# Id-routed gated expert update, then top-two mixture-of-experts feed-forward

A Trainium2 kernel in raw Bass, and a series of changes to it. Each change is traced through the code, then its result is given.

Tokens are grouped by expert into `TILES` row tiles, which the pool queue gathers into a ring of `RING` slots in `x_ring` and scatters to `x1_rows` when they are done. For each tile the vector queue normalises rows into `h`, the tensor queue transposes them and forms two products with that expert's context, and the scalar queue copies rounded high parts and applies Silu. A second phase runs per batch: a softmax gate picks two experts, `hidden` fills the `hid_ps` banks, the scalar queue applies Gelu, `weigh` scales the result, and `output` accumulates into the `o_ps` banks. Large products are split into high and low parts, so most take three matmuls. Counting semaphores, each naming a tile, block or batch, order the queues, and the tail loop from `PREP` to `TILES` overlaps the two phases.

## The inputs

The reference program's inputs, by name, type and shape:

~~~text
x: float32 [4, 512, 512]
itok_BxS_13_99985: int32 [4, 512]
ctx_2048: float32 [4, 512, 512]
g_xattn: float32 [1]
g_ffn: float32 [1]
L0_ffn_gate_W: float32 [6, 512]
L0_ffn_W1: float32 [6, 512, 352]
L0_ffn_b1: float32 [6, 352]
L0_ffn_W2: float32 [6, 352, 512]
L0_ffn_b2: float32 [6, 512]
~~~

## The kernel

This version passes the check below. Parts that the changes do not touch are left out, as marked.

~~~python
from contextlib import ExitStack
import math
import concourse.bass as bass
from concourse import mybir
FP32 = mybir.dt.float32
FP32R = mybir.dt.float32r
BF16 = mybir.dt.bfloat16
FP16 = mybir.dt.float16
I32 = mybir.dt.int32
U32 = mybir.dt.uint32
ALU = mybir.AluOpType
ACT = mybir.ActivationFunctionType
AX_X = mybir.AxisListType.X
P = 128
EPS = 1e-5
VOCAB = 25000
def at_least(engine, sem, value):
    if not (isinstance(value, int) and value <= 0):
        engine.wait_ge(sem, value)
def wait_apart(engine, sem, value, counted):
    engine.wait_ge(sem, value)
    if not isinstance(value, int):
        engine.sem_inc(counted, 1)
class Chain:
    def __init__(self, engine, sem, counted):
        self.engine, self.sem, self.counted, self.at = engine, sem, counted, 0
# ... lines 27 to 35 left out
    def run(self, ins, apart=False):
        self.wait(self.sign(ins), apart)
def flamingo_kernel(nc, x, ids, ctx, g_xattn, g_ffn, gate_w, w1, b1, w2, b2, out):
    B, S, D = x.shape
    E = ctx.shape[0]
    F1 = ctx.shape[1]
    NE, _, F2 = w1.shape
    N = B * S
    KD = D // P
    DS = D + 2
    KF1 = F1 // P
    IDC = N // P
    FIRST_BY_POOL = 3
    FAR = 1024.0
    AFTER_ROWS = E - 1
    WARM = (30, 10, 9, 5)
    TILES = N // P + E - 1
    RING = 7
    AHEAD = 4
    TT = S // P
    EARLY = TT + E - 1
    PREP = TILES - 7
    PAIRED = range(E + 1, TILES)
    LATER = TILES - E
    BY_ACT = (0, 1)
    BY_DVE = tuple(n for n in range(E * KD) if n not in BY_ACT)
    FC = -(-F2 // P)
    MA = F2 - (FC - 1) * P
    MB = P - MA
    LW = F2 - MB - (FC - 1) * P
    TABLES = KD + 2 * FC + 1
    ORDER = (tuple(range(FC)), (0, FC - 1, 1))
    REST = (FC - 1) * P
    W1N = KD * P + KD * REST
    WN = W1N + FC * D
    PARTS = [slice(0, KD * P), slice(KD * P, W1N), slice(W1N, WN)]
    EXPERT_IDS = VOCAB // E
# ... lines 73 to 75 left out
    x1_rows = nc.dram_tensor("x1_scratch", [N + TILES * P, DS], FP32, kind="Internal").ap()
    with ExitStack() as stack:
        def sb(name, shape, dt=FP32):
            return stack.enter_context(nc.sbuf_tensor(name, shape, dt))
        def sem(name):
            return stack.enter_context(nc.semaphore(name))
        banks = [stack.enter_context(nc.psum_tensor(f"bank{i}", [P, 512], FP32)) for i in range(8)]
# ... lines 83 to 99 left out
        CTX = E * KD * F1 * 4
        FIRST = [TT * D * 4, 2 * S * 4, KD * S * 4, KD * S * 4, X1B * 4]
# ... lines 102 to 136 left out
        def h2T_of(b, k):
            place = slice((b % 2) * (KD * S) + k * S, (b % 2) * (KD * S) + (k + 1) * S)
            if b == 0:
                place = slice(k * S, (k + 1) * S)
                return h2T_hi0[:, place], h2T_lo0[:, place]
            return ctx_hi[:, place], ctx_lo[:, place]
# ... lines 143 to 196 left out
        DIGITS = 2
        tile_hot = w_raw[0][:, 0:IDC * DIGITS * LATER // 2].bitcast(FP16).rearrange("p (c g j) -> p c g j", g=DIGITS, j=LATER)
        slot_hot = w_raw[1][:, 0:IDC * P // 2].bitcast(FP16).rearrange("p (c s) -> p c s", s=P)
        FIRST_AT = IDC * P // 2
# ... lines 201 to 264 left out
        w2_here = [sem(f"w2_here{s}") for s in range(2)]
        hi_done = [sem(f"hi_done{s}") for s in range(2)]
        lo_done = [sem(f"lo_done{s}") for s in range(2)]
        hid_done, gelu_done, a2_ready = sem("hid_done"), sem("gelu_done"), sem("a2_ready")
        pair_done, o_done, o_taken, out_stored = sem("pair_done"), sem("o_done"), sem("o_taken"), sem("out_stored")
        pads_made, waited = sem("pads_made"), sem("waited")
        b1_padded, masks_made = sem("b1_padded"), sem("masks_made")
        half_copied, folded = sem("half_copied"), sem("folded")
        tiles_landed, warmed = sem("tiles_landed"), sem("warmed")
        ctx_rest_done, ctx_lo_by_act = sem("ctx_rest_done"), sem("ctx_lo_by_act")
        block = stack.enter_context(nc.Block())
        W1_REST_DMAS, W2_DMAS = (2, 1), (3, 9)
        def b1_of(s, c, rows, e):
            place = (KD + s * FC + c) * NE
            return tables[rows, place:place + NE][:, bass.ds(e, 1)]
        primed = (o_taken, out_stored, gelu_done, a2_ready)
        def wait_primed(engine, sem, value):
            engine.wait_ge(sem, value + 1)
        def wait_pair(engine, b, s):
            if s == 0:
                engine.wait_ge(pair_done, b + 1)
            else:
                engine.wait_ge(o_done, TT * (b + 1))
        @block.sync
        def _(sp):
# ... lines 290 to 300 left out
            def load_experts(b):
# ... lines 302 to 319 left out
                sp.dma_start(blocks[0], w2_blocks(one, 0)).then_inc(w2_here[0], 16)
                sp.dma_start(first[0:MA, last], w2_rows(one, full, F2)).then_inc(w2_here[0], 16)
                sp.dma_start(first[MA:P, last], w2_rows(two, 0, MB)).then_inc(w2_here[0], 16)
                if b > 0:
# ... lines 324 to 332 left out
            def store(b):
                for t in range(TT):
                    wait_apart(sp, o_taken, TT * b + t + 2, waited)
                    sp.dma_start(out.rearrange("b s d -> (b s) d")[bass.ds(b * S + t * P, P), :],
                                 x1_of(b, t * DS, D)).then_inc(out_stored, 16)
            sp.wait_ge(ctxT_done, E * KD)
            sp.wait_ge(tiles_landed, EARLY)
            load_x1(0)
# ... lines 341 to 353 left out
        def _(pool):
# ... lines 355 to 370 left out
            pool.wait_ge(masks_made, 6)
            pool.tensor_tensor(bias_mask[:, 0:2], bias_mask[:, 0:2], bias_mix[:, 0:2], ALU.add).then_inc(masks_made, 1)
            pool.wait_ge(pslot_done, 1)
            for c in range(FIRST_BY_POOL):
                pool.tensor_scalar(slot_hot[:, c, :], col_h[:, :], pslot[:, c:c + 1], None, ALU.is_equal).then_inc(slot_hot_done, 1)
            def gather(j, r):
                pool.indirect_dma_start(x_ring[:, r * DS:r * DS + D], None, x_rows,
                                        bass.IndirectOffsetOnAxis(get_rows[:, j:j + 1], 0)).then_inc(gathered[r], 16)
            def inverse_root(j):
                pool.wait_ge(ve_ready, j + 1)
                pool.tensor_tensor(rstd1[:, :], ve1[:, :], half[:, 0:1],
                                   ALU.pow).then_inc(rstd_ready, 1)
            def scatter(j, r):
# ... lines 384 to 386 left out
                pool.indirect_dma_start(x1_rows, bass.IndirectOffsetOnAxis(put_rows[:, j:j + 1], 0),
                                        x_ring[:, r * DS:(r + 1) * DS], None).then_inc(scattered[r], 16)
            def landed(j):
                pool.wait_ge(scattered[j % RING], 16 * (j // RING) + 16)
                pool.sem_inc(tiles_landed, 1)
# ... lines 392 to 412 left out
            run(pool.tensor_tensor(ahead[:, :], jump[:, 0, :], jump[:, 1, :], ALU.add))
            pool.tensor_tensor(ptile[:, :], own_tile[:, :], ahead[:, :], ALU.add).then_inc(ptile_made, 1)
            inverse_root(E - 1)
            pool.wait_ge(routed, 2)
# ... lines 417 to 422 left out
                paired = j + 2 in PAIRED or j + 3 in PAIRED
                if paired and j + AHEAD < TILES:
                    inverse_root(j + AHEAD)
                scatter(j, j % RING)
                if not paired and j + AHEAD < TILES:
                    inverse_root(j + AHEAD)
                landed(j - 1)
                if j + RING - 1 < TILES:
                    gather(j + RING - 1, (j - 1) % RING)
            landed(TILES - 1)
        @block.vector
        def _(dve):
            chain = Chain(dve, dve_step, waited)
            run = chain.run
            dve.memset(ones_h[:, :], 1.0).then_inc(ones_made, 1)
            dve.memset(ones[:, :], 1.0).then_inc(ones_made, 1)
            dve.wait_ge(iota_made, 3)
            dve.tensor_copy(part[:, :], part_i[:, :]).then_inc(part_made, 1)
            run(dve.tensor_copy(col[:, :], col_i[:, :]))
            dve.wait_ge(part_made, 1)
            dve.tensor_scalar(ident[:, :], col[:, :], part[:, 0:1], None, ALU.is_equal).then_inc(consts_made, 1)
            dve.tensor_scalar(below[:, :], col[:, :], part[:, 0:1], None, ALU.is_gt).then_inc(consts_made, 1)
            dve.tensor_scalar(neg_ident[:, :], col[:, :], part[:, 0:1], -1.0, ALU.is_equal, ALU.mult).then_inc(consts_made, 1)
            dve.wait_ge(ones_made, 2)
            dve.tensor_scalar(early[:, :], ones[:, :], part[:, 0:1], float(S // IDC), ALU.mult, ALU.is_lt).then_inc(consts_made, 1)
            dve.tensor_copy(col_h[:, :], col[:, :]).then_inc(tables_made, 1)
# ... lines 449 to 462 left out
            with nc.allow_low_precision(reason="counts up to the number of columns are exact in bfloat16"):
                dve.tensor_reduce(rowcnt[:, :], member[:, :, :], AX_X, ALU.add).then_inc(rowcnt_done, 1)
            flat = member[:, :, :].rearrange("p e c -> p (e c)")
            run(dve.tensor_tensor_scan(scan0[:, 1:1 + E * IDC], ones[:, 0:E * IDC], flat, 0.0, ALU.mult, ALU.add))
# ... lines 467 to 469 left out
            SHIFT = P.bit_length() - 1
# ... lines 471 to 512 left out
            def rows_statistics(j):
                dve.wait_ge(gathered[j % RING], 16 * (j // RING) + 16)
                run(dve.bn_stats(stats1[:, :], ring_row(j, 0, D)), apart=True)
                run(dve.bn_aggr(mv1[:, :], stats1[:, :]))
                dve.tensor_scalar(ve1[:, :], mv1[:, 1:2], EPS, None, ALU.add).then_inc(ve_ready, 1)
            def add(j, bank):
                dve.wait_ge(y_done, j + 1)
                place = ring_row(j, 0, D)
                dve.scalar_tensor_tensor(place, bank[:, :], tg[:, 0:1], place, ALU.mult, ALU.add).then_inc(y_taken, 1)
            def statistics(j):
                wait_apart(dve, y_taken, j + 1, waited)
                run(dve.bn_stats(stats2[:, :], ring_row(j, 0, D)), apart=True)
                run(dve.bn_aggr(mv2[:, :], stats2[:, :]))
                dve.tensor_tensor(ring_row(j, D, 2), mv2[:, :], eps_row[:, :], ALU.add).then_inc(x1_ready, 1)
            def residual(j, bank=y_ps):
                add(j, bank)
                statistics(j)
            def normalise(j):
                dve.wait_ge(rstd_ready, j + 1)
                at_least(dve, hT_done, j)
                dve.tensor_scalar(h[:, :], ring_row(j, 0, D), mv1[:, 0:1], rstd1[:, :],
                                  ALU.subtract, ALU.mult).then_inc(h_ready, 1)
            def h_low(j):
                dve.wait_ge(hT_hi_done, j + 1)
                hi, lo = hT_of(j)
                dve.tensor_tensor(lo[:, :, :].rearrange("p k t -> p (k t)"), hT_bank(j)[:, :],
                                  hi[:, :, :].rearrange("p k t -> p (k t)").bitcast(FP32),
                                  ALU.subtract).then_inc(hT_lo_done, 1)
            def a_low(j, bank=aT_ps, hi=aT_hi, lo=aT_lo):
                dve.wait_ge(aT_hi_done, j + 1)
                dve.tensor_tensor(lo[:, :, :].rearrange("p k t -> p (k t)"), bank[:, :],
                                  hi[:, :, :].rearrange("p k t -> p (k t)").bitcast(FP32),
                                  ALU.subtract).then_inc(aT_lo_done, 1)
            def up(j):
                dve.wait_ge(silu_done, j + 1)
                dve.tensor_tensor(a[:, :], z_bank(j)[:, :], a[:, :], ALU.mult).then_inc(a_ready, 1)
# ... lines 549 to 612 left out
            def ffn_normalise(b, ts=range(TT)):
                at_least(dve, h2T_done, KD * b)
                for t in ts:
                    dve.wait_ge(x1_here[t], 16 * b + 16)
                    dve.tensor_scalar(h2[:, t * D:(t + 1) * D], x1_of(b, t * DS, D), x1_of(b, t * DS + D, 1),
                                      x1_of(b, t * DS + D + 1, 1), ALU.subtract, ALU.mult).then_inc(h2_ready, 1)
            def ffn_h_low(b, banks, ks=range(KD)):
                for k in ks:
                    dve.wait_ge(h2T_hi_done, KD * b + k + 1)
                    hi, lo = h2T_of(b, k)
                    dve.tensor_tensor(lo, banks[k % len(banks)][:, :], hi.bitcast(FP32),
                                      ALU.subtract).then_inc(h2T_lo_done, 1)
            def scale_logits(b):
                dve.wait_ge(logit_done, b + 1)
                run(dve.tensor_scalar(logit[:, :], t_ps[0][0:1, 0:NE], 1.0 / S, None, ALU.mult))
                dve.tensor_reduce(neg_max[:, :], logit[:, :], AX_X, ALU.max, negate=True).then_inc(neg_max_ready, 1)
            def choose(b):
                dve.wait_ge(expo_done, b + 1)
# ... lines 631 to 633 left out
                dve.max_index(top_idx[:, :], top[:, :], prob[:, :]).then_inc(gate_ready, 1)
            def mixing(b):
                run(dve.tensor_tensor(tsum[:, :], top[:, 0:1], top[:, 1:2], ALU.add))
                run(dve.reciprocal(tinv[:, :], tsum[:, :]))
                run(dve.tensor_scalar(mix1[:, 0:2], top[:, 0:2], tinv[:, 0:1], tg[0:1, 1:2], ALU.mult, ALU.mult))
                run(dve.tensor_copy(mix1[:, 2:4].bitcast(FP32R), mix1[:, 0:2]))
                dve.tensor_tensor(mix1[:, 4:6], mix1[:, 0:2], mix1[:, 2:4], ALU.subtract).then_inc(mix1_ready, 1)
            def spread_mix(b):
                dve.wait_ge(mix_spread, b + 1)
                spread, at = mix_bank(b), (b % 2) * 3
                dve.tensor_copy(mix[:, at:at + 2], spread[:, 0:2])
                dve.tensor_copy(mix[0:MA, at + 2:at + 3], spread[0:MA, 0:1])
                dve.tensor_copy(mix[MA:P, at + 2:at + 3], spread[MA:P, 1:2])
                run(dve.tensor_tensor(bias_mix[LW:P, :], spread[LW:P, 2:6], bias_mask[LW:P, :], ALU.mult))
                dve.tensor_reduce(bias_of[LW:P, b % 2:b % 2 + 1], bias_mix[LW:P, :], AX_X, ALU.add).then_inc(mix_ready, 1)
            def split_low(b, s, piece):
                dve.wait_ge(hi_done[s], len(PARTS) * b + piece + 1)
                raw, hi, lo = w_raw[s], w_hi[s], w_lo[s]
                if s == 0 or piece == 0:
                    dve.tensor_tensor(part_of(lo, piece), part_of(raw, piece), part_of(hi, piece).bitcast(FP32),
                                      ALU.subtract).then_inc(lo_done[s], 1)
                elif piece == 1:
                    dve.tensor_tensor(rest_of(hi, P + LW, REST), rest_of(raw, P, P + LW), rest_of(hi, P, P + LW).bitcast(FP32),
                                      ALU.subtract)
                    dve.tensor_tensor(rest_of(lo, 0, P), rest_of(raw, 0, P), rest_of(hi, 0, P).bitcast(FP32),
                                      ALU.subtract).then_inc(lo_done[s], 1)
                else:
                    dve.tensor_tensor(lo[:, W1N:WN - D], raw[:, W1N:WN - D], hi[:, W1N:WN - D].bitcast(FP32),
                                      ALU.subtract).then_inc(lo_done[s], 1)
            def split_low_last(b):
                dve.wait_ge(hi_done[1], len(PARTS) * (b + 1))
                raw, hi, lo = w_raw[1], w_hi[1], w_lo[1]
                last = slice(WN - D, WN)
                dve.tensor_tensor(lo[MA:P, last], b2_rows[MA:P, :], lo[MA:P, last].bitcast(FP32), ALU.subtract)
                dve.tensor_tensor(lo[0:LW, last], raw[0:LW, last], hi[0:LW, last].bitcast(FP32), ALU.subtract)
            def fold(b):
                dve.wait_ge(half_copied, b + 1)
                bank = hid_ps[(FC + ORDER[1].index(FC - 1)) % 2]
                dve.tensor_tensor(act[0:LW, 0, :], bank[0:LW, :], act[0:LW, 0, :], ALU.add).then_inc(folded, 1)
            def fill_bias(b):
                dve.tensor_scalar(a2_lo[LW:P, FC - 1, :].rearrange("p (t s) -> p t s", s=P),
                                  ones[LW:P, :].unsqueeze(1).to_broadcast([P - LW, TT, P]),
                                  bias_of[LW:P, b % 2:b % 2 + 1], None, ALU.mult)
            def weigh_last(b):
                dve.wait_ge(gelu_done, (2 * b + 1) * FC + ORDER[1].index(FC - 1) + 2)
                w = mix[0:LW, (b % 2) * 3 + 1:(b % 2) * 3 + 2]
                src = act_last[0:LW, :]
                c = FC - 1
                run(dve.tensor_scalar(a2_hi[0:LW, c, :], src, w, None, ALU.mult))
                dve.tensor_scalar(a2_lo[0:LW, c, :], src, w, None, ALU.mult)
                dve.scalar_tensor_tensor(a2_hi[LW:P, c, :], src, w, a2_hi[0:LW, c, :].bitcast(FP32),
                                         ALU.mult, ALU.subtract).then_inc(a2_ready, 1)
            def weigh(b, s, c):
                dve.wait_ge(gelu_done, (2 * b + s) * FC + ORDER[s].index(c) + 2)
                if 2 * b + s > 0:
                    wait_pair(dve, *divmod(2 * b + s - 1, 2))
                if s == 0 and c == 0:
                    dve.wait_ge(mix_ready, b + 1)
                src = act[:, c % 2, :] if c < FC - 1 else act_last[:, :]
                column = (b % 2) * 3 + (s if c < FC - 1 else 2)
                w = mix[:, column:column + 1]
                run(dve.tensor_scalar(a2_hi[:, c, :], src, w, None, ALU.mult))
                dve.scalar_tensor_tensor(a2_lo[:, c, :], src, w, a2_hi[:, c, :].bitcast(FP32),
                                         ALU.mult, ALU.subtract).then_inc(a2_ready, 1)
            def finish(b):
                for t in range(TT):
                    dve.wait_ge(o_done, TT * b + t + 1)
                    place = x1_of(b, t * DS, D)
                    dve.tensor_tensor(place, o_ps[t][:, :], place, ALU.add).then_inc(o_taken, 1)
            for j in range(PREP, TILES):
                if j == PREP + 5:
                    dve.wait_ge(masks_made, 7)
                    spread_mix(0)
                if j == PREP + 3:
                    scale_logits(0)
                add(j - 2, y_ps)
                a_low(j - 1)
                if j + 2 < TILES:
                    rows_statistics(j + 2)
                statistics(j - 2)
                if j == PREP + 4:
                    mixing(0)
                up(j)
                if j + 2 < TILES:
                    normalise(j + 2)
                if j + 1 < TILES:
                    h_low(j + 1)
                if j < PREP + 2:
                    half_of_batch = TT // 2 * (j - PREP)
                    ffn_normalise(0, range(half_of_batch, half_of_batch + TT // 2))
                if j == PREP + 3:
                    choose(0)
                if PREP + 3 <= j:
                    ffn_h_low(0, o_ps, [j - PREP - 3])
                if j == PREP + 5:
                    split_low(0, 0, 0)
                    split_low(0, 0, 1)
                if j == TILES - 1:
                    split_low(0, 0, 2)
            a_low(TILES - 1, hT_ps, hT_hi, hT_lo)
            residual(TILES - 2)
            residual(TILES - 1, aT_ps)
            def batch(b, more):
                weigh(b, 0, 0)
                weigh(b, 0, 1)
                split_low(b, 1, 0)
                split_low(b, 1, 1)
                weigh(b, 0, 2)
                if more:
                    ffn_normalise(b + 1)
                split_low_last(b)
                if more:
                    ffn_h_low(b + 1, t_ps)
                    scale_logits(b + 1)
                    choose(b + 1)
                    mixing(b + 1)
                split_low(b, 1, 2)
                weigh(b, 1, 0)
                fill_bias(b)
                fold(b)
                weigh_last(b)
                weigh(b, 1, 1)
                if more:
                    spread_mix(b + 1)
                    for piece in range(len(PARTS)):
                        split_low(b + 1, 0, piece)
                finish(b)
# ... lines 761 to 764 left out
        def _(sc):
# ... lines 766 to 769 left out
            def h_high(j):
                sc.wait_ge(hT_done, j + 1)
                at_least(sc, z_done, j if j > 1 else 0)
                sc.activation(hT_of(j)[0][:, :, :].rearrange("p k t -> p (k t)"), hT_bank(j)[:, :], ACT.Copy).then_inc(hT_hi_done, 1)
            def a_high(j):
                sc.wait_ge(aT_done, j + 1)
                at_least(sc, y_done, j)
                sc.activation(aT_hi[:, :, :].rearrange("p k t -> p (k t)"), aT_ps[:, :], ACT.Copy).then_inc(aT_hi_done, 1)
            def silu_of(j):
                sc.wait_ge(z_done, j + 1)
                sc.activation(a[:, :], z_bank(j)[:, :], ACT.Silu).then_inc(silu_done, 1)
            warming = Chain(sc, warmed, waited)
            def bring_tables(function):
                warming.run(sc.activation(warm[:, :], tg[0:1, :], function))
            def ctx_high(n):
                sc.wait_ge(ctxT_done, n + 1)
                sc.activation(ctx_hi[:, n * F1:(n + 1) * F1], o_ps[n % 4][:, :], ACT.Copy).then_inc(ctx_hi_done, 1)
            def ctx_low_alone(n):
                sc.wait_ge(ctx_rest_done, BY_ACT.index(n) + 1)
                sc.activation(ctx_lo[:, n * F1:(n + 1) * F1], o_ps[n % 4][:, :], ACT.Copy).then_inc(ctx_lo_by_act, 1)
            sc.wait_ge(tanh_in, 1)
            sc.activation(tg[:, :], z_ps[:, 0:2], ACT.Tanh).then_inc(tg_done, 1)
            sc.wait_ge(tg_done, 1)
            bring_tables(ACT.Silu)
            ctx_high(0)
            ctx_high(1)
            ctx_high(2)
            ctx_low_alone(0)
            ctx_high(3)
            ctx_low_alone(1)
            for n in range(4, 8):
                ctx_high(n)
            sc.wait_ge(gwT_done, 1)
            sc.activation(tables[:, :], y_ps[:, 0:TABLES * NE], ACT.Copy).then_inc(gwT_copied, 1)
            for n in range(8, 12):
                ctx_high(n)
# ... lines 806 to 826 left out
            def split_high(b, s, piece):
# ... lines 828 to 831 left out
                if s == 1 and piece == 2:
                    sc.activation(w_lo[1][LW:P, WN - D:WN], b2_rows[LW:P, :], ACT.Copy)
                sc.activation(part_of(w_hi[s], piece, s), part_of(w_raw[s], piece, s), ACT.Copy).then_inc(hi_done[s], 1)
            def gelu_of(b, s, c, chosen):
                k = s * FC + ORDER[s].index(c)
                wait_primed(sc, a2_ready, 2 * FC * b + max(k - FC + 1, 0))
                if c < FC - 1:
                    sc.wait_ge(hid_done, 2 * FC * b + k + 1)
                    sc.activation(act[:, c % 2, :], hid_ps[k % 2][:, :], ACT.Gelu,
                                  bias=b1_of(s, c, slice(0, P), chosen[s])).then_inc(gelu_done, 1)
                elif s == 0:
                    sc.wait_ge(hid_done, 2 * FC * b + k + 1)
                    sc.activation(act_last[0:MA, :], hid_ps[k % 2][0:MA, :], ACT.Gelu, bias=b1_of(0, c, slice(0, MA), chosen[0]))
                    sc.activation(act_last[MA:P, :], hid_ps[k % 2][MA:P, :], ACT.Gelu,
                                  bias=b1_of(1, FC, slice(MA, P), chosen[1])).then_inc(gelu_done, 1)
                else:
                    sc.wait_ge(hid_done, 2 * FC * b + k + 1)
                    wait_primed(sc, a2_ready, (2 * b + 1) * FC + 1)
                    sc.activation(act[0:LW, 0, :], hid_ps[k % 2][LW:P, :], ACT.Copy).then_inc(half_copied, 1)
                    sc.wait_ge(folded, b + 1)
                    sc.activation(act_last[0:LW, :], act[0:LW, 0, :], ACT.Gelu,
                                  bias=b1_of(1, c, slice(0, LW), chosen[1])).then_inc(gelu_done, 1)
            for j in range(PREP, TILES):
                a_high(j - 1)
# ... lines 856 to 868 left out
            sc.wait_ge(aT_done, TILES)
            sc.activation(hT_hi[:, :, :].rearrange("p k t -> p (k t)"), hT_ps[:, :], ACT.Copy).then_inc(aT_hi_done, 1)
            sc.wait_ge(gwT_copied, 1)
            def batch(b, more):
                bring_tables(ACT.Gelu)
                wait_apart(sc, gate_ready, b + 1, waited)
                chosen = [sc.value_load(top_idx[0:1, s:s + 1], min_val=0, max_val=NE - 1) for s in range(2)]
                gelu_of(b, 0, 0, chosen)
                split_high(b, 1, 0)
                split_high(b, 1, 1)
                gelu_of(b, 0, 1, chosen)
                split_high(b, 1, 2)
                for c in range(2, FC):
                    gelu_of(b, 0, c, chosen)
                if more:
                    ffn_h_high(b + 1, t_ps)
                    bring_tables(ACT.Exp)
                    exponents(b + 1)
                    bring_tables(ACT.Gelu)
                for c in ORDER[1]:
                    gelu_of(b, 1, c, chosen)
                if more:
                    for piece in range(len(PARTS)):
                        split_high(b + 1, 0, piece)
            for b in range(0, B - 1):
                batch(b, True)
            batch(B - 1, False)
        @block.tensor
        def _(pe):
            def warm_up(count, bank=o_ps[3]):
                for _ in range(count):
                    pe.transpose(bank[:, 0:P], ident[:, :], ident[:, :])
            pe.wait_ge(ones_made, 1)
            for _ in range(WARM[0]):
                pe.matmul(o_ps[3][:, 0:P], ones_h[:, :], ones_h[:, :], start=True, stop=True)
            pe.wait_ge(consts_made, 4)
            pe.wait_ge(ones_made, 2)
            pe.wait_ge(rowcnt_done, 1)
            pe.matmul(hT_ps[:, 0:E], below[:, :], rowcnt[:, :], start=True, stop=True)
            pe.matmul(hT_ps[:, E:2 * E], early[:, :], rowcnt[:, :], start=True, stop=True)
            pe.matmul(hT_ps[:, 2 * E:3 * E], ones_h[:, :], rowcnt[:, :], start=True, stop=True).then_inc(counts_done, 1)
            def spread_gates():
                pe.wait_ge(gates_here, 32)
                pe.matmul(z_ps[:, 0:2], ones[0:1, :], gates_in[0:1, :], start=True, stop=True).then_inc(tanh_in, 1)
            def turn_small_tables():
                pe.wait_ge(gw_here, 32)
                for k in range(KD):
                    pe.transpose(y_ps[:, k * NE:(k + 1) * NE], gw_rows[:, k * P:(k + 1) * P], ident[0:NE, 0:NE])
                pe.wait_ge(b1_padded, 2)
                starts = [MA, MA + P, MA + 2 * P, MA + MB, MA + MB + P, MA + MB + 2 * P, 0]
                for c, start in enumerate(starts):
                    last = pe.transpose(y_ps[:, (KD + c) * NE:(KD + c + 1) * NE], b1_rows[:, start:start + P], ident[0:NE, 0:NE])
                last.then_inc(gwT_done, 1)
            def invert(bank, slots, tiles, size):
                for c in range(IDC):
                    last = pe.matmul(bank[:, 0:DIGITS * size], slots[:, c, :],
                                     tiles[:, c].rearrange("p g j -> p (g j)"), start=(c == 0), stop=(c == IDC - 1))
                return last
            def split_product(dst, stationary, moving, first, last):
                s_hi, s_lo = stationary
                m_hi, m_lo = moving
                pe.matmul(dst, s_hi, m_lo, start=first, stop=False)
                pe.matmul(dst, s_hi, m_hi, start=False, stop=False)
                return pe.matmul(dst, s_lo, m_hi, start=False, stop=last)
            def transpose_h(j):
                pe.wait_ge(h_ready, j + 1)
                at_least(pe, hT_lo_done, j if j > 1 else 0)
                for k in range(KD):
                    last = pe.transpose(hT_bank(j)[:, k * P:(k + 1) * P], h[:, k * P:(k + 1) * P], ident[:, :])
                last.then_inc(hT_done, 1)
            def transpose_a(j, bank=aT_ps):
                pe.wait_ge(a_ready, j + 1)
                if j == 0:
                    pe.wait_ge(hT_lo_done, 2)
                at_least(pe, aT_lo_done, j)
                for k in range(KF1):
                    last = pe.transpose(bank[:, k * P:(k + 1) * P], a[:, k * P:(k + 1) * P], ident[:, :])
                last.then_inc(aT_done, 1)
            def expert_of(j):
                return j if j < E else pe.value_load(te_i[0:1, bass.ds(j - E, 1)], min_val=0, max_val=E - 1)
            def expert_product(e, dst, src_hi, src_lo, lo_done, count, first_wait=None, middle=None, between=None):
                def product(k, src, weights, first, last):
                    return pe.matmul(dst[:, :], src[:, k, :], weights[:, bass.ds(e * (KD * F1) + k * F1, F1)],
# ... lines 952 to 958 left out
                if middle:
                    middle()
                pe.wait_ge(lo_done, count)
                for k in range(KD):
                    if between and k == KD - 1:
# ... lines 964 to 968 left out
            def by_dve_until(n):
                return sum(m < n for m in BY_DVE)
            def first_product(j, e, middle=None):
                def low_context():
                    pe.wait_ge(ctx_lo_by_act, by_act_until((j + 1) * KD))
                    pe.wait_ge(ctx_lo_done, by_dve_until((j + 1) * KD))
                pe.wait_ge(hT_hi_done, j + 1)
                at_least(pe, a_ready, j if j > 1 else 0)
                if j < E:
                    pe.wait_ge(ctx_hi_done, (j + 1) * KD)
                hi, lo = hT_of(j)
                expert_product(e, z_bank(j), hi, lo, hT_lo_done, j + 1, low_context if j < E else None,
                               middle).then_inc(z_done, 1)
            def second_product(j, e, between=None):
                pe.wait_ge(aT_hi_done, j + 1)
                at_least(pe, y_taken, j)
                expert_product(e, y_ps, aT_hi, aT_lo, aT_lo_done, j + 1, between=between).then_inc(y_done, 1)
            def transpose_ctx(n):
                e, k = divmod(n, KD)
                if k == 0:
                    pe.wait_ge(ctx_here[e], 16)
                if n >= 4 and n - 4 in BY_ACT:
                    pe.wait_ge(ctx_lo_by_act, by_act_until(n - 3))
                elif n >= 4:
                    pe.wait_ge(ctx_lo_done, by_dve_until(n - 3))
                for m in range(KF1):
                    last = pe.transpose(o_ps[n % 4][:, m * P:(m + 1) * P], raw_ctx[:, e, m, k * P:(k + 1) * P], ident[:, :])
                last.then_inc(ctxT_done, 1)
            def rest_of_ctx(n):
                pe.wait_ge(ctx_hi_done, n + 1)
# ... lines 999 to 1002 left out
                pe.matmul(o_ps[n % 4][:, :], neg_ident[:, :], ctx_hi[:, n * F1:(n + 1) * F1],
                          start=False, stop=True).then_inc(ctx_rest_done, 1)
            spread_gates()
            warm_up(WARM[1])
# ... lines 1007 to 1011 left out
            pe.wait_ge(first_hot_done, 1)
            invert(aT_ps, slot_hot, first_hot, E).then_inc(first_rows_done, 1)
            transpose_ctx(3)
            rest_of_ctx(1)
            for n in range(4, 8):
                transpose_ctx(n)
            turn_small_tables()
            for n in range(8, 12):
                transpose_ctx(n)
            pe.wait_ge(tg_done, 1)
            warm_up(WARM[2], z_ps)
            transpose_h(0)
            warm_up(WARM[3], z_ps)
            first_product(0, 0, lambda: transpose_h(1))
            first_product(1, 1)
            transpose_a(0)
            transpose_h(2)
            transpose_ctx(12)
            transpose_ctx(13)
            second_product(0, 0)
            transpose_ctx(14)
            transpose_ctx(15)
            pe.wait_ge(tile_hot_done, 1)
            pe.wait_ge(ctx_lo_done, by_dve_until(13))
            invert(o_ps[0], slot_hot, tile_hot, LATER).then_inc(rows_done, 1)
            def tile_step(j):
                if j == E:
                    pe.wait_ge(te_made, 1)
                e_before, e = expert_of(j - 1), expert_of(j)
                transpose_a(j - 1)
                if j in PAIRED:
                    transpose_h(j + 1)
                first_product(j, e)
                if j not in PAIRED:
                    transpose_h(j + 1)
                second_product(j - 1, e_before)
            for j in range(2, PREP):
                tile_step(j)
            def transpose_h2(b, ks):
                pe.wait_ge(h2_ready, TT * b + TT)
                for k in ks:
                    if k == 1:
                        pe.wait_ge(mix_ready, b)
                    pe.wait_ge(h2T_lo_done, KD * b + max(k - 1, 0))
# ... lines 1056 to 1059 left out
            def transpose_first_h2():
                pe.wait_ge(h2_ready, TT)
                for k in range(KD):
                    for t in range(TT):
                        last = pe.transpose(o_ps[k][:, t * P:(t + 1) * P],
                                            h2[:, t * D + k * P:t * D + (k + 1) * P], ident[:, :])
                    last.then_inc(h2T_done, 1)
            def logits(b):
                if isinstance(b, int) and b == 0:
                    pe.wait_ge(h2T_hi_done, KD)
                    pe.wait_ge(hT_lo_done, PREP + 4)
                else:
                    pe.wait_ge(h2T_hi_done, KD * b + KD)
                    pe.wait_ge(h2T_lo_done, KD * b + KD - 1)
                for k in range(KD):
                    last = pe.matmul(t_ps[0][0:1, 0:NE], hsum[:, k:k + 1], gwT[:, k, :], start=(k == 0), stop=(k == KD - 1))
                last.then_inc(logit_done, 1)
            def spread_mix(b):
                pe.wait_ge(mix1_ready, b + 1)
                pe.matmul(mix_bank(b)[:, 0:6], ones[0:1, :], mix1[:, :], start=True, stop=True).then_inc(mix_spread, 1)
            def hidden_block(b, s, c, k):
                if k == 0:
                    pe.wait_ge(lo_done[s], len(PARTS) * b + min(c, 1) + 1)
                if c == 0:
                    pe.wait_ge(h2T_lo_done, KD * b + k + 1)
                col0 = k * P if c == 0 else KD * P + k * REST + (c - 1) * P
                bank = hid_ps[(s * FC + ORDER[s].index(c)) % 2]
                if s == 1 and c == FC - 1:
                    h_hi, h_lo = h2T_of(b, k)
                    both, high = w_hi[1][:, col0:col0 + P], w_hi[1][:, col0:col0 + LW]
                    if k < KD - 1:
                        pe.matmul(bank[:, :], both, h_hi, start=(k == 0), stop=False)
                    last = pe.matmul(bank[0:LW, :], high, h_lo, start=False, stop=False)
                    if k == KD - 1:
                        last = pe.matmul(bank[:, :], both, h_hi, start=False, stop=True)
                    return last
                return split_product(bank[:, :], (w_hi[s][:, col0:col0 + P], w_lo[s][:, col0:col0 + P]),
                                     h2T_of(b, k), k == 0, k == KD - 1)
            def hidden(b, s, more=False):
                for n, c in enumerate(ORDER[s]):
                    k6 = s * FC + n
                    wait_primed(pe, gelu_done, 2 * FC * b + max(k6 - 1, 0))
                    for k in range(1 if b == 0 and k6 == 0 else 0, KD):
                        last = hidden_block(b, s, c, k)
                        if more and b == 0 and n == 0 and k == 1:
                            logits(b + 1)
                    last.then_inc(hid_done, 1)
                    if more and n == FC - 1:
                        spread_mix(b + 1)
            def output(b, s, cs, ts=range(TT)):
                pe.wait_ge(lo_done[s], len(PARTS) * (b + 1))
                for c in cs:
                    pe.wait_ge(a2_ready, (2 * b + s) * FC + ORDER[s].index(c) + 2)
                if s == 0 and cs[0] == 0:
                    wait_primed(pe, o_taken, TT * b)
                for t in ts:
                    for c in cs:
                        place = slice(W1N + c * D, W1N + (c + 1) * D)
                        a2 = (a2_hi[:, c, t * P:(t + 1) * P], a2_lo[:, c, t * P:(t + 1) * P])
                        if s == 1 and c == FC - 1:
                            pe.matmul(o_ps[t][:, :], a2[0], w_hi[1][:, place], start=False, stop=False)
                            last = pe.matmul(o_ps[t][:, :], a2[1], w_lo[1][:, place], start=False, stop=False)
                        else:
                            last = split_product(o_ps[t][:, :], a2, (w_hi[s][:, place], w_lo[s][:, place]),
                                                 s == 0 and c == 0, s == 1 and c == ORDER[1][-1])
                    if s == 1 and cs[-1] == ORDER[1][-1]:
                        last.then_inc(o_done, 1)
                return last
            e_before, e = expert_of(PREP - 1), expert_of(PREP)
            for j in range(PREP, TILES):
                if j == PREP + 3:
                    logits(0)
                transpose_a(j - 1)
                if j == PREP + 3:
                    pe.wait_ge(neg_max_ready, 1)
                if j + 1 < TILES:
                    transpose_h(j + 1)
                first_product(j, e)
                if j + 1 < TILES:
                    if j == PREP + 2:
                        transpose_first_h2()
                    second_product(j - 1, e_before)
                    e_before, e = e, expert_of(j + 1)
                else:
                    second_product(j - 1, e_before, lambda: transpose_a(TILES - 1, hT_ps))
                if j == PREP + 4:
                    pe.wait_ge(h2T_lo_done, 1)
                    spread_mix(0)
# ... lines 1148 to 1153 left out
            def batch(b, more):
                hidden(b, 0)
                output(b, 0, full)
                if more and b > 0:
                    transpose_h2(b + 1, (0, 1))
                output(b, 0, [FC - 1], range(0, TT // 2))
                if more:
                    transpose_h2(b + 1, (2, 3) if b > 0 else (0, 1))
                output(b, 0, [FC - 1], range(TT // 2, TT)).then_inc(pair_done, 1)
                if more and b > 0:
                    logits(b + 1)
                elif more:
                    transpose_h2(b + 1, (2, 3))
                hidden(b, 1, more)
                for c in ORDER[1]:
                    output(b, 1, [c])
            for b in range(0, B - 1):
                batch(b, True)
            batch(B - 1, False)
_INS = ["x", "itok_BxS_13_99985", "ctx_2048", "g_xattn", "g_ffn", "L0_ffn_gate_W", "L0_ffn_W1", "L0_ffn_b1",
        "L0_ffn_W2", "L0_ffn_b2"]
def kernel(**inputs):
    import numpy as _np
    import concourse.bacc as _bacc
    from concourse import mybir as _mybir
# ... lines 1179 to 1181 left out
    for name in _INS:
        a = _np.ascontiguousarray(inputs[name])
        arrays[f"in_{name}"] = a
        args.append(nc.dram_tensor(f"in_{name}", a.shape, _mybir.dt.from_np(a.dtype), kind="ExternalInput").ap())
    shape = inputs["x"].shape
    args.append(nc.dram_tensor("out_0", shape, _mybir.dt.float32, kind="ExternalOutput").ap())
# ... lines 1188 to 1191 left out
~~~

## The check

Each version is built for the chip and then run in the instruction-level simulator with its race detector on. The run must end, and the outputs must be finite and agree with the reference within bounds. A version can fail by a data race (a PSUM bank conflict among them), a semaphore race, a deadlock, NaN or inf, wrong values, a read of memory that it has not written, or a refusal by the build. The simulator fills memory that was never written with NaN and refuses most reads of bytes that still belong to an earlier tile.

## Change 1, to the kernel above

~~~diff
--- before.py
+++ after.py
@@ -675,7 +675,7 @@
                                   ones[LW:P, :].unsqueeze(1).to_broadcast([P - LW, TT, P]),
                                   bias_of[LW:P, b % 2:b % 2 + 1], None, ALU.mult)
             def weigh_last(b):
-                dve.wait_ge(gelu_done, (2 * b + 1) * FC + ORDER[1].index(FC - 1) + 2)
+                dve.wait_ge(gelu_done, (2 * b + 2) * FC + 1)
                 w = mix[0:LW, (b % 2) * 3 + 1:(b % 2) * 3 + 2]
                 src = act_last[0:LW, :]
                 c = FC - 1
@@ -684,7 +684,7 @@
                 dve.scalar_tensor_tensor(a2_hi[LW:P, c, :], src, w, a2_hi[0:LW, c, :].bitcast(FP32),
                                          ALU.mult, ALU.subtract).then_inc(a2_ready, 1)
             def weigh(b, s, c):
-                dve.wait_ge(gelu_done, (2 * b + s) * FC + ORDER[s].index(c) + 2)
+                dve.wait_ge(gelu_done, (2 * b + s) * FC + c + 2)
                 if 2 * b + s > 0:
                     wait_pair(dve, *divmod(2 * b + s - 1, 2))
                 if s == 0 and c == 0:
@@ -706,18 +706,15 @@
                     spread_mix(0)
                 if j == PREP + 3:
                     scale_logits(0)
-                add(j - 2, y_ps)
                 a_low(j - 1)
+                if j + 1 < TILES:
+                    normalise(j + 1)
+                residual(j - 2)
+                if j + 1 < TILES:
+                    h_low(j + 1)
+                up(j)
                 if j + 2 < TILES:
                     rows_statistics(j + 2)
-                statistics(j - 2)
-                if j == PREP + 4:
-                    mixing(0)
-                up(j)
-                if j + 2 < TILES:
-                    normalise(j + 2)
-                if j + 1 < TILES:
-                    h_low(j + 1)
                 if j < PREP + 2:
                     half_of_batch = TT // 2 * (j - PREP)
                     ffn_normalise(0, range(half_of_batch, half_of_batch + TT // 2))
@@ -734,14 +731,13 @@
             residual(TILES - 2)
             residual(TILES - 1, aT_ps)
             def batch(b, more):
-                weigh(b, 0, 0)
-                weigh(b, 0, 1)
-                split_low(b, 1, 0)
-                split_low(b, 1, 1)
-                weigh(b, 0, 2)
+                for c in range(FC):
+                    weigh(b, 0, c)
+                    if c < 2:
+                        split_low(b, 1, c)
                 if more:
                     ffn_normalise(b + 1)
-                split_low_last(b)
+                split_low(b, 1, 2)
                 if more:
                     ffn_h_low(b + 1, t_ps)
                     scale_logits(b + 1)
~~~

The change rewrites the `gelu_done` counts in `weigh` and `weigh_last`, reorders the vector queue's tail loop without `mixing(0)`, and calls `split_low(b, 1, 2)` where `split_low_last(b)` stood. Two things are to be checked: whether `mix1_ready` is raised for the first batch before `spread_mix(0)` needs it, and whether `normalise` runs once per tile, so that `h_ready` counts tiles.

`mixing` is what raises `mix1_ready`, and the calls left are `mixing(b + 1)` in `batch`, after the tail loop. The tensor queue's `spread_mix(0)` at `PREP + 4` waits for `mix1_ready` 1, and the vector queue's `spread_mix(0)` at `PREP + 5` waits for `mix_spread` 1, so neither passes. That circle would close four iterations into the loop.

In the removed lines the loop's first `normalise` is `normalise(PREP + 2)`, which waits for `hT_done` `PREP + 2`. The last of those counts is `transpose_h(PREP + 1)`, which itself waits for `h_ready` `PREP + 2`. For the kernel above to pass that point, tiles 0 to `PREP + 1` were normalised ahead of the loop, in code the diff leaves alone.

The new loop calls `normalise(j + 1)`, so at `j == PREP` it writes tile `PREP + 1` into `h` a second time. Its waits, `rstd_ready` `PREP + 2` and `hT_done` `PREP + 1`, were met for the first writing. `transpose_h(PREP + 1)`, released by that first writing, reads `h` and only then raises `hT_done` to `PREP + 2`. Nothing orders the second write after these reads.

Verdict: it fails with a data race.

Result: the version failed with a data race.

~~~text
RaceCondition: Single-core race (core 0)
WRITE(h) without proper synchronization with prior op READ(h) which is PE instruction #552, but this WRITE is only synchronized with PE instructions through #551.
Prior Instruction I-3719 :  PE Matmult wait:S[hT_lo_done]>=13 out=[dt.float32@bank0_set:[[512, 128], [1, 128]]] in=[dt.float32@ident_set:[[128, 128], [1, 128]], dt.float32@h_set:[[512, 128], [1, 128]]] start_tensor_calc=True stop_tensor_calc=True is_transpose=True tile_size=(128, 128) tile_position=(0, 0) 
[cut]
~~~

## Change 2, to the kernel above

~~~diff
--- before.py
+++ after.py
@@ -1018,10 +1018,7 @@
             turn_small_tables()
             for n in range(8, 12):
                 transpose_ctx(n)
-            pe.wait_ge(tg_done, 1)
-            warm_up(WARM[2], z_ps)
             transpose_h(0)
-            warm_up(WARM[3], z_ps)
             first_product(0, 0, lambda: transpose_h(1))
             first_product(1, 1)
             transpose_a(0)
@@ -1039,11 +1036,8 @@
                     pe.wait_ge(te_made, 1)
                 e_before, e = expert_of(j - 1), expert_of(j)
                 transpose_a(j - 1)
-                if j in PAIRED:
-                    transpose_h(j + 1)
                 first_product(j, e)
-                if j not in PAIRED:
-                    transpose_h(j + 1)
+                transpose_h(j + 1)
                 second_product(j - 1, e_before)
             for j in range(2, PREP):
                 tile_step(j)
~~~

The change removes the tensor queue's `tg_done` wait and the two warm-ups on `z_ps`, and makes `tile_step` issue `transpose_h(j + 1)` after `first_product(j, e)` for every tile. Two things are to be checked: whether other waits order the Tanh read of `z_ps` before `first_product` writes there, and whether no wait of `first_product(j, e)` depends on `transpose_h(j + 1)`.

`spread_gates` writes `z_ps[:, 0:2]` and raises `tanh_in`; the Tanh reads those columns and raises `tg_done` on completion. The scalar queue executes `sc.wait_ge(tg_done, 1)` before its first `ctx_high`, and `ctx_high` raises `ctx_hi_done`. `first_product(0, 0)` reaches `pe.wait_ge(ctx_hi_done, (j + 1) * KD)` before any matmul of its own, so its writes stand behind the finished Tanh without the tensor queue's own `tg_done` wait. The removed warm-ups raise no semaphore, so no reader waits on them.

`tile_step` runs for `j` from 2 to `PREP - 1`, and the order alters for `j` in `PAIRED`, from `E + 1` up, so the context waits under `j < E` are not concerned. There `first_product(j, e)` waits for `a_ready` `j`, `hT_hi_done` `j + 1` and `hT_lo_done` `j + 1`. `transpose_a(j - 1)`, issued just before it, already waits for `a_ready` `j`. `transpose_h(j + 1)` waits for `hT_lo_done` `j + 1` before it touches its bank, and `h_low(j)` raises that count only after `hT_hi_done` `j + 1`. Every one of these counts exists without the transpose, so issuing it later closes no circle.

Verdict: it passes the check.

Result: the version passed the check.

## Change 3, to the kernel above

~~~diff
--- before.py
+++ after.py
@@ -1083,7 +1083,7 @@
                 if c == 0:
                     pe.wait_ge(h2T_lo_done, KD * b + k + 1)
                 col0 = k * P if c == 0 else KD * P + k * REST + (c - 1) * P
-                bank = hid_ps[(s * FC + ORDER[s].index(c)) % 2]
+                bank = hid_ps[(s * FC + c) % 2]
                 if s == 1 and c == FC - 1:
                     h_hi, h_lo = h2T_of(b, k)
                     both, high = w_hi[1][:, col0:col0 + P], w_hi[1][:, col0:col0 + LW]
@@ -1096,20 +1096,20 @@
                 return split_product(bank[:, :], (w_hi[s][:, col0:col0 + P], w_lo[s][:, col0:col0 + P]),
                                      h2T_of(b, k), k == 0, k == KD - 1)
             def hidden(b, s, more=False):
-                for n, c in enumerate(ORDER[s]):
-                    k6 = s * FC + n
+                for c in range(FC):
+                    k6 = s * FC + c
                     wait_primed(pe, gelu_done, 2 * FC * b + max(k6 - 1, 0))
                     for k in range(1 if b == 0 and k6 == 0 else 0, KD):
                         last = hidden_block(b, s, c, k)
-                        if more and b == 0 and n == 0 and k == 1:
-                            logits(b + 1)
                     last.then_inc(hid_done, 1)
-                    if more and n == FC - 1:
+                    if more and b == 0 and c == 0:
+                        logits(b + 1)
+                    if more and c == (1 if b == 0 else 0):
                         spread_mix(b + 1)
             def output(b, s, cs, ts=range(TT)):
                 pe.wait_ge(lo_done[s], len(PARTS) * (b + 1))
                 for c in cs:
-                    pe.wait_ge(a2_ready, (2 * b + s) * FC + ORDER[s].index(c) + 2)
+                    pe.wait_ge(a2_ready, (2 * b + s) * FC + c + 2)
                 if s == 0 and cs[0] == 0:
                     wait_primed(pe, o_taken, TT * b)
                 for t in ts:
~~~

The change makes the tensor queue's `hidden` run blocks in ascending order, picks the `hid_ps` bank and `a2_ready` count from `c`, and moves `logits` and `spread_mix`. Two things are to be checked: whether each `a2_ready` count in `output` covers the block it multiplies, and whether `gelu_of` and `fold` find block `c` in the `hid_ps` bank they read at their `hid_done` count.

For the second expert the vector queue calls `weigh(b, 1, 0)`, `weigh_last(b)` and `weigh(b, 1, 1)`, which raise `a2_ready` to `(2 * b + 1) * FC` plus 2, 3 and 4. `batch` still calls `output(b, 1, [c])` for `c` in `ORDER[1]`, which is 0, 2, 1. With `c + 2` as offset these wait for 2, 4 and 3. Block 2 waits for all three, and block 1 follows it on the same queue, so both operands are ready.

`hidden(b, 1)` now issues blocks 0, 1, 2 and picks `hid_ps[(3 + c) % 2]`: banks 1, 0, 1. The scalar queue keeps `ORDER[1]` and `hid_ps[k % 2]`. `gelu_of(b, 1, 2)` has `k` = 4, waits for the fifth `hid_done` of the batch and copies from `hid_ps[0]`; `fold` adds the same bank. That bank holds block 1. `gelu_of(b, 1, 1)` has `k` = 5, waits for the sixth and reads `hid_ps[1]`, which holds block 2.

The counts are all met, so nothing stops. The second expert's block 1 is handled as block 2 and block 2 as block 1, each with the other's bias and W2 rows, and `out` is wrong.

Verdict: it gives wrong values.

Result: the version gave wrong values.

~~~text
output 0 (4, 512, 512): relative error 4.710e-02 (under 2e-2 is asked for); farthest at (2, 160, 495): 0.5943201780319214 for 0.8503596782684326
~~~
